# A change to a kernel

A Trainium2 kernel in Tile. Each change is traced through the code before it is run; then its result is given, and at the end why.

## The inputs

From the reference program:

~~~python
kernel_name = 'mk_xattn_seq_d4_seqx_r8_47b00c'
~~~

The reference program's inputs, by name, type and shape:

~~~text
x: float32 [16, 56, 256]
ctx_1024: float32 [16, 1500, 128]
pos_1xS: int32 [1, 56]
mask_BxS2_bk0: bool [16, 1500]
mask_BxS_ik0: int32 [16, 56]
L0_xattn_W_mem: float32 [256, 128]
L0_xattn_W_gate: float32 [256, 512]
L0_xattn_b_gate: float32 [256]
L0_xattn_norm_w: float32 [256]
L1_xattn_ln_q_g: float32 [256]
L1_xattn_ln_q_b: float32 [256]
L1_xattn_Wq: float32 [256, 1024]
L1_xattn_Wkv: float32 [128, 2048]
L1_xattn_Wo: float32 [1024, 256]
L1_xattn_attn_gate: float32 [1]
L1_xattn_ln_ff_g: float32 [256]
L1_xattn_ln_ff_b: float32 [256]
L1_xattn_W1: float32 [256, 1024]
L1_xattn_W2: float32 [1024, 256]
L1_xattn_ff_gate: float32 [1]
L2_xattn_ln_in_w: float32 [256]
L2_xattn_ln_post_attn_w: float32 [256]
L2_xattn_ln_post_cross_w: float32 [256]
L2_xattn_v_qkv: float32 [256, 768]
L2_xattn_l_qkv: float32 [256, 768]
L2_xattn_v_dense: float32 [256, 256]
L2_xattn_l_dense: float32 [256, 256]
L2_xattn_cq_w: float32 [256, 128]
L2_xattn_ckv_w: float32 [128, 256]
L2_xattn_cdense_w: float32 [128, 256]
L2_xattn_v_gate: float32 [256, 688]
L2_xattn_v_up: float32 [256, 688]
L2_xattn_v_down: float32 [688, 256]
L2_xattn_l_gate: float32 [256, 688]
L2_xattn_l_up: float32 [256, 688]
L2_xattn_l_down: float32 [688, 256]
L3_xattn_ln_q_g: float32 [256]
L3_xattn_ln_q_b: float32 [256]
L3_xattn_Wq: float32 [256, 1024]
L3_xattn_Wkv: float32 [128, 2048]
L3_xattn_Wo: float32 [1024, 256]
L3_xattn_attn_gate: float32 [1]
L3_xattn_ln_ff_g: float32 [256]
L3_xattn_ln_ff_b: float32 [256]
L3_xattn_W1: float32 [256, 1024]
L3_xattn_W2: float32 [1024, 256]
L3_xattn_ff_gate: float32 [1]
~~~

## The kernel

This version passes the check below.

~~~python
from contextlib import ExitStack
from functools import partial
import concourse.bass as bass
import concourse.tile as tile
from concourse import mybir
from concourse.masks import make_identity
from concourse._compat import with_exitstack
F32 = mybir.dt.float32
BF16 = mybir.dt.bfloat16
I32 = mybir.dt.int32
U32 = mybir.dt.uint32
U8 = mybir.dt.uint8
AF = mybir.ActivationFunctionType
ALU = mybir.AluOpType
AX = mybir.AxisListType
PSUM = bass.MemoryType.PSUM
B, N, M = 16, 56, 1500
D, DM = 256, 128
G = 4
NG = B // G
T = G * N
NT = G // 2
TP = 2 * N
NC, CP = 12, 125
H = 16
R = H * N
UW = 4 * N
FFI = 1024
I2 = 688
NF2 = 6
BIG = 1.0e30
VEC = {
    n: 2 * i
    for i, n in enumerate(
        [
            "L1_ln_q_g", "L1_ln_q_b", "L1_ln_ff_g", "L1_ln_ff_b",
            "L2_ln_in_w", "L2_ln_post_cross_w", "L2_ln_post_attn_w",
            "L3_ln_q_g", "L3_ln_q_b", "L3_ln_ff_g", "L3_ln_ff_b",
        ]
    )
}
GATE = {"L1_attn": 0, "L1_ff": 1, "L3_attn": 2, "L3_ff": 3}
@with_exitstack
def tile_kernel(ctx: ExitStack, tc: tile.TileContext, a, layers=4, groups=NG):
    nc = tc.nc
    const = ctx.enter_context(tc.tile_pool(name="const", bufs=1))
    wpool = ctx.enter_context(tc.tile_pool(name="w", bufs=4))
    kpool = ctx.enter_context(tc.tile_pool(name="ctxp", bufs=2))
    big = ctx.enter_context(tc.tile_pool(name="big", bufs=2))
    ppool = ctx.enter_context(tc.tile_pool(name="pp", bufs=3))
    spool = ctx.enter_context(tc.tile_pool(name="sums", bufs=2))
    xpool = ctx.enter_context(tc.tile_pool(name="xp", bufs=2))
    small = ctx.enter_context(tc.tile_pool(name="small", bufs=12))
    ps_s = ctx.enter_context(tc.tile_pool(name="ps_s", bufs=3, space=PSUM))
    ps_t = ctx.enter_context(tc.tile_pool(name="ps_t", bufs=1, space=PSUM))
    ps_o = ctx.enter_context(tc.tile_pool(name="ps_o", bufs=2, space=PSUM))
    ps_m = ctx.enter_context(tc.tile_pool(name="ps_m", bufs=2, space=PSUM))
    def psum(pool, tag):
        return pool.tile([128, 512], F32, tag=tag, name=tag)
    def mm():
        return psum(ps_m, "mm")
    def stat(w):
        return small.tile([128, w], F32, tag="stat", name="stat", padded_shape=[128, 16])
    def load_kt(b):
        kt = kpool.tile([DM, M], F32, tag="kt", name="kt")
        nc.sync.dma_start(kt, a["ctxT"][b])
        return kt
    def load_kv(b):
        kv = kpool.tile([CP, NC, DM], F32, tag="kv", name="kv")
        nc.sync.dma_start(kv, a["ctx"][b])
        return kv
    def room(name):
        return ppool.tile([128, NC * UW], F32, tag="x", name=name)
    def load_w(*parts, tag="w", bufs=None):
        w = wpool.tile([128, 2048], F32, tag=tag, bufs=bufs, name=tag)
        got, at = [], 0
        for src, c, f in parts:
            view = w[:, at : at + c * f].rearrange("p (c f) -> p c f", c=c)
            rows = src.shape[0]
            full = rows // 128
            nc.sync.dma_start(
                view[:, :full, :], src[: full * 128, :].rearrange("(c p) f -> p c f", p=128)
            )
            if rows % 128:
                nc.sync.dma_start(view[: rows % 128, full, :], src[full * 128 :, :])
            got.append(view)
            at += c * f
        return got
    xs = []
    for gi in range(groups):
        x = const.tile([TP, NT, D], F32, name=f"x{gi}")
        nc.sync.dma_start(x, a["x"][gi * T : (gi + 1) * T, :].rearrange("(i p) d -> p i d", p=TP))
        xs.append(x)
    ident = const.tile([128, 128], F32, name="ident")
    make_identity(nc, ident)
    hm = const.tile([128, 24], F32, name="hm")
    nc.sync.dma_start(hm, a["head_masks"])
    m_self, m_cross = hm[:, 0:8], hm[:, 8:24]
    causal = const.tile([TP, N], F32, name="causal")
    nc.sync.dma_start(causal, a["causal"])
    vecs = const.tile([128, 22], F32, name="vecs")
    nc.sync.dma_start(vecs, a["vecs"])
    gates = const.tile([128, 4], F32, name="gates")
    nc.sync.dma_start(gates, a["gates"].to_broadcast([128, 4]))
    nc.scalar.activation(gates, gates, AF.Tanh)
    nw_b = const.tile([TP, D], F32, name="nw_b")
    nc.sync.dma_start(nw_b, a["norm_w"].to_broadcast([TP, D]))
    bg_b = const.tile([TP, D], F32, name="bg_b")
    nc.sync.dma_start(bg_b, a["b_gate"].to_broadcast([TP, D]))
    eps5 = const.tile([128, 1], F32, name="eps5")
    nc.vector.memset(eps5, 1e-5)
    eps6 = const.tile([128, 1], F32, name="eps6")
    nc.vector.memset(eps6, 1e-6)
    mask8 = const.tile([CP, B, NC], U8, name="mask8")
    nc.sync.dma_start(mask8, a["mask_k"])
    mcol = const.tile([CP, B, NC], F32, name="mcol")
    nc.vector.tensor_scalar(mcol, mask8, BIG, -BIG, ALU.mult, ALU.add)
    ones = const.tile([CP, 128], F32, name="ones")
    nc.vector.memset(ones, 1.0)
    vm = const.tile([128, B, N], BF16, name="vm")
    nvm = const.tile([128, B, N], BF16, name="nvm")
    tt = room("tt").bitcast(I32)
    nc.sync.dma_start(tt[:, : B * N], a["token_types"].to_broadcast([128, B * N]))
    is1 = room("is1")
    nc.vector.tensor_scalar(is1[:, : B * N], tt[:, : B * N], 1.0, None, ALU.is_equal)
    is1v = is1[:, : B * N].rearrange("p (b n) -> p b n", b=B)
    nc.vector.memset(vm, 0.0)
    nc.vector.tensor_mul(vm[:, :, : N - 1], is1v[:, :, : N - 1], is1v[:, :, 1:])
    nc.vector.tensor_scalar(nvm, vm, -1.0, 1.0, ALU.mult, ALU.add)
    rope = const.tile([TP, 32], F32, name="rope")
    tab = const.tile([N, 33], F32, name="tab")
    nc.sync.dma_start(tab, a["rope_table"])
    posi = const.tile([N, N], I32, name="posi")
    nc.sync.dma_start(posi, a["positions"].to_broadcast([N, N]))
    posf = const.tile([N, N], F32, name="posf")
    nc.vector.tensor_copy(posf, posi)
    wrap = const.tile([N, N], F32, name="wrap")
    nc.vector.tensor_scalar(wrap, posf, 0.0, float(N), ALU.is_lt, ALU.mult)
    nc.vector.tensor_add(posf, posf, wrap)
    nc.vector.tensor_scalar(posf, posf, 0.0, float(N - 1), ALU.max, ALU.min)
    pick = const.tile([N, 2, N], F32, name="pick")
    for i in range(2):
        nc.vector.tensor_scalar(pick[:, i, :], posf, tab[:, 32:33], None, ALU.is_equal)
    rp = mm()
    nc.tensor.matmul(
        rp[:TP, :32], pick.rearrange("p i n -> p (i n)"), tab[:, 0:32], start=True, stop=True
    )
    nc.vector.tensor_copy(rope, rp[:TP, :32])
    def scalar_copy(out, in_, scale=1.0):
        nc.scalar.activation(out, in_, AF.Copy, scale=scale)
    def to_T(xn):
        p = mm()
        for c in range(2):
            for i in range(NT):
                nc.tensor.transpose(
                    p[:, c * T + i * TP : c * T + (i + 1) * TP],
                    xn[:, i, c * 128 : (c + 1) * 128],
                    ident[:TP, :TP],
                )
        return p[:, : 2 * T].rearrange("p (c t) -> p c t", c=2)
    def layernorm_T(x, g, b):
        st = stat(NT * 6)[:TP]
        mv = stat(NT * 2)[:TP]
        for i in range(NT):
            nc.vector.bn_stats(st[:, i * 6 : i * 6 + 6], x[:, i, :])
            nc.vector.bn_aggr(mv[:, i * 2 : i * 2 + 2], st[:, i * 6 : i * 6 + 6])
        rstd = stat(NT)[:TP]
        nc.scalar.activation(
            rstd, mv.rearrange("p (i s) -> p i s", s=2)[:, :, 1], AF.Sqrt, bias=eps5[:TP]
        )
        nc.vector.reciprocal(rstd, rstd)
        xn = xpool.tile([TP, NT, D], F32, tag="xn", name="xn")
        for i in range(NT):
            nc.vector.tensor_scalar(
                xn[:, i, :], x[:, i, :], mv[:, 2 * i : 2 * i + 1], rstd[:, i : i + 1],
                ALU.subtract, ALU.mult,
            )
        p = to_T(xn)
        xT = xpool.tile([128, 2, T], F32, tag="xT", bufs=5, name="xT")
        gc, bc = VEC[g], VEC[b]
        for c in range(2):
            nc.vector.tensor_scalar(
                xT[:, c, :], p[:, c, :], vecs[:, gc + c : gc + c + 1],
                vecs[:, bc + c : bc + c + 1], ALU.mult, ALU.add,
            )
        return xT
    def rms_rstd(x):
        ss = stat(NT)[:TP]
        sq = xpool.tile([TP, NT, D], F32, tag="xn", name="sq")
        for i in range(NT):
            nc.scalar.activation(sq[:, i, :], x[:, i, :], AF.Square, accum_out=ss[:, i : i + 1])
        rstd = stat(NT)[:TP]
        nc.scalar.activation(rstd, ss, AF.Sqrt, bias=eps6[:TP], scale=1.0 / D)
        nc.vector.reciprocal(rstd, rstd)
        return rstd
    def rmsnorm_T(x, w, gi, masked):
        rstd = rms_rstd(x)
        xn = xpool.tile([TP, NT, D], F32, tag="xn", name="xn")
        for i in range(NT):
            nc.vector.tensor_scalar(
                xn[:, i, :], x[:, i, :], rstd[:, i : i + 1], None, ALU.mult
            )
        p = to_T(xn)
        wc = VEC[w]
        if not masked:
            xT = xpool.tile([128, 2, T], F32, tag="xT", bufs=5, name="xT")
            for c in range(2):
                nc.vector.tensor_scalar(
                    xT[:, c, :], p[:, c, :], vecs[:, wc + c : wc + c + 1], None, ALU.mult
                )
            return xT
        out = []
        for m in (vm, nvm):
            xT = xpool.tile([128, 2, T], F32, tag="xT", bufs=5, name="xT")
            mrow = m[:, gi * G : (gi + 1) * G, :].rearrange("p b n -> p (b n)")
            for c in range(2):
                nc.vector.scalar_tensor_tensor(
                    xT[:, c, :], p[:, c, :], vecs[:, wc + c : wc + c + 1], mrow,
                    ALU.mult, ALU.mult,
                )
            out.append(xT)
        return out
    def attend(segs, kvs, out):
        w = UW // len(segs)
        x = room("x")[:CP].rearrange("p (c r) -> p c r", c=NC)
        step = 2 if w == UW else 6
        for i, (q, kt, mask) in enumerate(segs):
            for c0 in range(0, NC, step):
                sc = psum(ps_s, "sc")
                for j in range(step):
                    c = c0 + j
                    nc.tensor.matmul(
                        sc[:CP, j * w : (j + 1) * w], kt[:, c * CP : (c + 1) * CP], q,
                        start=True, stop=True,
                    )
                src = sc[:CP, : step * w].rearrange("p (c r) -> p c r", c=step)
                dst = x[:, c0 : c0 + step, i * w : (i + 1) * w]
                on_dve = (c0 // step) % 3 == 1
                if mask is None:
                    if on_dve:
                        nc.vector.tensor_copy(dst, src)
                    else:
                        scalar_copy(dst, src)
                    continue
                for j in range(step):
                    m = mask[:, c0 + j : c0 + j + 1]
                    if on_dve:
                        nc.vector.tensor_scalar(dst[:, j], src[:, j], m, None, ALU.add)
                    else:
                        nc.scalar.activation(dst[:, j], src[:, j], AF.Identity, bias=m)
        top = spool.tile([CP, 2, UW], F32, tag="top", name="top")
        nc.vector.tensor_tensor(top, x[:, 0:2], x[:, 2:4], ALU.max)
        for c in range(4, NC, 2):
            nc.vector.tensor_tensor(top, top, x[:, c : c + 2], ALU.max)
        nc.vector.tensor_tensor(top[:, 0], top[:, 0], top[:, 1], ALU.max)
        t = psum(ps_t, "t")
        for j in range(2):
            nc.tensor.transpose(
                t[:TP, j * CP : (j + 1) * CP], top[:, 0, j * TP : (j + 1) * TP], ident[:CP, :CP]
            )
        nm = stat(2)[:TP]
        nc.vector.tensor_reduce(
            nm, t[:TP, : 2 * CP].rearrange("p (j k) -> p j k", j=2), AX.X, ALU.max, negate=True
        )
        for j in range(2):
            nc.tensor.transpose(
                t[:CP, 256 + j * TP : 256 + (j + 1) * TP],
                nm[:, j : j + 1].to_broadcast([TP, CP]), ident[:TP, :TP],
            )
        low = spool.tile([CP, UW], F32, tag="low", name="low")
        scalar_copy(low, t[:CP, 256 : 256 + UW])
        for c in range(0, NC, 3):
            part = x[:, c : c + 3]
            nc.gpsimd.tensor_tensor(
                part, part, low.unsqueeze(1).to_broadcast([CP, 3, UW]), ALU.add
            )
            nc.scalar.activation(part, part, AF.Exp)
        total = spool.tile([CP, 2, UW], F32, tag="total", name="total")
        nc.gpsimd.tensor_tensor(total, x[:, 0:2], x[:, 2:4], ALU.add)
        for c in range(4, NC, 2):
            nc.gpsimd.tensor_tensor(total, total, x[:, c : c + 2], ALU.add)
        nc.gpsimd.tensor_tensor(total[:, 0], total[:, 0], total[:, 1], ALU.add)
        o = psum(ps_o, "o")
        last = None
        for i, kv in enumerate(kvs):
            for c in range(NC):
                av = nc.tensor.matmul(
                    o[:, i * w : (i + 1) * w], kv[:, c, :], x[:, c, i * w : (i + 1) * w],
                    start=(c == 0), stop=(c == NC - 1), skip_group_check=True,
                )
                if c == 0:
                    in_order(av, last)
            last = av
        den = nc.tensor.matmul(
            o[:, 256 : 256 + UW], ones, total[:, 0], start=True, stop=True, skip_group_check=True
        )
        in_order(den, last)
        rd = spool.tile([128, UW], F32, tag="rd", name="rd")
        nc.vector.reciprocal(rd, o[:, 256 : 256 + UW])
        nc.vector.tensor_tensor(out, o[:, :UW], rd, ALU.mult)
    def in_order(later, earlier):
        if earlier is not None:
            tc.add_manual_dep(
                later.ins, earlier.ins.name,
                mybir.DependencyInfo(mybir.DependencyClass.NoSync, mybir.DependencyReason.DATA),
                reason="groups of sums in a bank",
            )
    def units(qa, kt, kv, mask, ot):
        for u in range(0, R, UW):
            attend([(qa[:, u : u + UW], kt, mask)], [kv], ot[:, u : u + UW])
    def long_tile(name):
        return big.tile([128, 1920], F32, tag="qT", name=name)
    def pre0(gi):
        x = xs[gi]
        w_mem, w_memT, w_gateT = load_w(
            (a["L0_W_mem"], 2, DM), (a["L0_W_memT"], 1, D), (a["L0_W_gateT"], 4, D)
        )
        w_memT = w_memT[:, 0, :]
        p = to_T(x)
        l0 = long_tile("l0")
        hT = l0[:, : 2 * T].rearrange("p (c t) -> p c t", c=2)
        nc.vector.tensor_copy(hT, p)
        q = mm()
        for c in range(2):
            nc.tensor.matmul(q[:, :T], w_mem[:, c, :], hT[:, c, :], start=(c == 0), stop=(c == 1))
        qT = l0[:, 2 * T : 3 * T]
        scalar_copy(qT, q[:, :T], 1.0 / 16.0)
        return hT, qT, l0[:, 3 * T : 4 * T], w_memT, w_gateT
    def att0(gi, state):
        hT, qT, cT, w_memT, w_gateT = state
        segs = [
            (qT[:, b * N : (b + 1) * N], load_kt(gi * G + b), None) for b in range(G)
        ]
        attend(segs, [load_kv(gi * G + b) for b in range(G)], cT)
    def post0(gi, state):
        x = xs[gi]
        hT, qT, cT, w_memT, w_gateT = state
        mp = mm()
        for c in range(2):
            nc.tensor.matmul(
                mp[:, c * T : (c + 1) * T], w_memT[:, c * 128 : (c + 1) * 128], cT,
                start=True, stop=True,
            )
        mT = xpool.tile([128, 2, T], F32, tag="xT", bufs=5, name="mT")
        scalar_copy(mT, mp[:, : 2 * T].rearrange("p (c t) -> p c t", c=2))
        gp = mm()
        for i in range(NT):
            for f in range(4):
                src = hT if f < 2 else mT
                nc.tensor.matmul(
                    gp[:TP, i * D : (i + 1) * D], src[:, f % 2, i * TP : (i + 1) * TP],
                    w_gateT[:, f, :], start=(f == 0), stop=(f == 3),
                )
        gate = xpool.tile([TP, NT, D], F32, tag="xn", name="gate")
        for i in range(NT):
            nc.vector.tensor_add(gate[:, i, :], gp[:TP, i * D : (i + 1) * D], bg_b)
        nc.scalar.activation(gate, gate, AF.Sigmoid)
        np_ = mm()
        for i in range(NT):
            nc.tensor.matmul(
                np_[:TP, i * D : (i + 1) * D], cT[:, i * TP : (i + 1) * TP], w_memT,
                start=True, stop=True,
            )
        nc.vector.tensor_mul(
            gate, np_[:TP, : NT * D].rearrange("p (i d) -> p i d", i=NT), gate
        )
        nc.vector.tensor_add(x, x, gate)
        rstd = rms_rstd(x)
        for i in range(NT):
            nc.vector.scalar_tensor_tensor(
                x[:, i, :], x[:, i, :], rstd[:, i : i + 1], nw_b, ALU.mult, ALU.mult
            )
    heads_w = {}
    def pre13(name, gi):
        x = xs[gi]
        if name not in heads_w:
            heads_w[name] = load_w(
                (a[name + "_WkT"], 8, DM), (a[name + "_Wv"], 1, H * 64), tag="wl", bufs=1
            )
        (wq,) = load_w((a[name + "_Wq"], 2, H * 64))
        xT = layernorm_T(x, name + "_ln_q_g", name + "_ln_q_b")
        qT = long_tile("qT")[:, : 8 * T].rearrange("p (j t) -> p j t", j=8)
        for j0 in range(0, 8, 2):
            p = mm()
            for j in range(2):
                for c in range(2):
                    nc.tensor.matmul(
                        p[:, j * T : (j + 1) * T],
                        wq[:, c, (j0 + j) * 128 : (j0 + j + 1) * 128], xT[:, c, :],
                        start=(c == 0), stop=(c == 1),
                    )
            scalar_copy(
                qT[:, j0 : j0 + 2, :], p[:, : 2 * T].rearrange("p (j t) -> p j t", j=2), 0.125
            )
        return [qT, absorbed(name, qT, 0)]
    def absorbed(name, qT, pr):
        wkT = heads_w[name][0]
        tok = slice(pr * TP, (pr + 1) * TP)
        qa = big.tile([128, 2, H, N], F32, tag="qa", name="qa")
        for e in range(2):
            for j0 in range(0, 8, 4):
                p = mm()
                for j in range(4):
                    nc.tensor.matmul(
                        p[:, j * TP : (j + 1) * TP],
                        wkT[e * 64 : (e + 1) * 64, j0 + j, :],
                        qT[e * 64 : (e + 1) * 64, j0 + j, tok],
                        start=True, stop=True,
                    )
                for b in range(2):
                    src = p[:, : 4 * TP].rearrange("p (j b n) -> p b j n", b=2, n=N)[:, b]
                    dst = qa[:, b].rearrange("p (j e) n -> p e j n", e=2)[:, e, j0 : j0 + 4]
                    if b:
                        nc.vector.tensor_copy(dst, src)
                    else:
                        scalar_copy(dst, src)
        return qa
    def att13(name, gi, state):
        qT, qa = state
        wv = heads_w[name][1][:, 0, :]
        oT = big.tile([128, 8, T], F32, tag="hT", bufs=3, name="oT")
        for pr in range(NT):
            tok = slice(pr * TP, (pr + 1) * TP)
            after = absorbed(name, qT, pr + 1) if pr + 1 < NT else None
            ot = big.tile([128, 2, H, N], F32, tag="ot", name="ot")
            for b in range(2):
                bi = gi * G + pr * 2 + b
                units(
                    qa[:, b].rearrange("p h n -> p (h n)"), load_kt(bi), load_kv(bi), mcol[:, bi],
                    ot[:, b].rearrange("p h n -> p (h n)"),
                )
            for j0 in range(0, 8, 4):
                p = mm()
                for j in range(4):
                    for e in range(2):
                        h = 2 * (j0 + j) + e
                        nc.tensor.matmul(
                            p[e * 64 : (e + 1) * 64, j * TP : (j + 1) * TP],
                            wv[:, h * 64 : (h + 1) * 64], ot[:, :, h, :],
                            start=True, stop=True,
                        )
                scalar_copy(
                    oT[:, j0 : j0 + 4, tok], p[:, : 4 * TP].rearrange("p (j t) -> p j t", j=4)
                )
            qa = after
        state.append(oT)
    def post13(name, gi, state):
        x = xs[gi]
        oT = state[2]
        gc = GATE[name + "_attn"]
        (wo,) = load_w((a[name + "_Wo"], 8, D))
        p = mm()
        for i in range(NT):
            for j in range(8):
                nc.tensor.matmul(
                    p[:TP, i * D : (i + 1) * D], oT[:, j, i * TP : (i + 1) * TP], wo[:, j, :],
                    start=(j == 0), stop=(j == 7),
                )
        xf = x.rearrange("p i d -> p (i d)")
        nc.vector.scalar_tensor_tensor(
            xf, p[:TP, : NT * D], gates[:TP, gc : gc + 1], xf, ALU.mult, ALU.add
        )
        (w1,) = load_w((a[name + "_W1"], 2, FFI))
        xT = layernorm_T(x, name + "_ln_ff_g", name + "_ln_ff_b")
        hT = big.tile([128, 8, T], F32, tag="hT", bufs=3, name="hT")
        for j0 in range(0, 8, 2):
            p = mm()
            for j in range(2):
                for c in range(2):
                    nc.tensor.matmul(
                        p[:, j * T : (j + 1) * T],
                        w1[:, c, (j0 + j) * 128 : (j0 + j + 1) * 128], xT[:, c, :],
                        start=(c == 0), stop=(c == 1),
                    )
            nc.scalar.activation(
                hT[:, j0 : j0 + 2, :], p[:, : 2 * T].rearrange("p (j t) -> p j t", j=2), AF.Gelu
            )
        (w2,) = load_w((a[name + "_W2"], 8, D))
        p = mm()
        for i in range(NT):
            for j in range(8):
                nc.tensor.matmul(
                    p[:TP, i * D : (i + 1) * D], hT[:, j, i * TP : (i + 1) * TP], w2[:, j, :],
                    start=(j == 0), stop=(j == 7),
                )
        nc.vector.scalar_tensor_tensor(
            xf, p[:TP, : NT * D], gates[:TP, gc + 1 : gc + 2], xf, ALU.mult, ALU.add
        )
    def self_attention(qT, kT, vb, b, cT):
        tok = slice(b * N, (b + 1) * N)
        sp = psum(ps_s, "sc")
        tmp = room("tmp")
        qblk = tmp[:, :R].rearrange("p (c h n) -> p c h n", c=2, h=8)
        for c in range(2):
            nc.vector.tensor_tensor(
                qblk[:, c], qT[:, c, tok].unsqueeze(1).to_broadcast([128, 8, N]),
                m_self.unsqueeze(2).to_broadcast([128, 8, N]), ALU.mult,
            )
            for j in range(4):
                at = (c * 4 + j) * N
                nc.tensor.matmul(
                    sp[:TP, at : at + N],
                    qblk[:, c, 2 * j : 2 * j + 2, :].rearrange("p h n -> p (h n)"),
                    kT[:, c, tok], start=True, stop=True,
                )
        s = tmp[:TP, R : R + 8 * N].rearrange("p (j k) -> p j k", j=8)
        nc.vector.tensor_tensor(
            s, sp[:TP, : 8 * N].rearrange("p (j k) -> p j k", j=8),
            causal.unsqueeze(1).to_broadcast([TP, 8, N]), ALU.add,
        )
        mx = stat(8)[:TP]
        nc.vector.tensor_reduce(mx, s, AX.X, ALU.max)
        nc.vector.tensor_tensor(s, s, mx.unsqueeze(2).to_broadcast([TP, 8, N]), ALU.subtract)
        nc.scalar.activation(s, s, AF.Exp)
        den = stat(8)[:TP]
        nc.vector.tensor_reduce(den, s, AX.X, ALU.add)
        nc.vector.reciprocal(den, den)
        nc.vector.tensor_tensor(s, s, den.unsqueeze(2).to_broadcast([TP, 8, N]), ALU.mult)
        pt = tmp[:N, R + 8 * N : 2 * R + 8 * N].rearrange("p (c r) -> p c r", c=2)
        for c in range(2):
            t = psum(ps_s, "sc")
            for j in range(4):
                nc.tensor.transpose(
                    t[:N, j * TP : (j + 1) * TP], s[:, c * 4 + j, :], ident[:TP, :TP]
                )
            scalar_copy(pt[:, c, :], t[:N, : 4 * TP])
            o = mm()
            nc.tensor.matmul(
                o[:, : 8 * N], vb[:, c * 128 : (c + 1) * 128], pt[:, c, :], start=True, stop=True
            )
            own_heads(o[:, : 8 * N], m_self, 8, tmp[:, 2 * R + 8 * N :], cT[:, c, tok])
    def own_heads(o, m, nh, own, out):
        own = own.rearrange("p (h n) -> p h n", h=nh)
        nc.vector.tensor_tensor(
            own, o.rearrange("p (h n) -> p h n", h=nh),
            m.unsqueeze(2).to_broadcast([128, nh, N]), ALU.mult,
        )
        nc.vector.tensor_reduce(out, own.rearrange("p h n -> p n h"), AX.X, ALU.add)
    def pre2(gi):
        x = xs[gi]
        xf = x.rearrange("p i d -> p (i d)")
        (wqv,) = load_w((a["L2_v_qkv"], 2, 3 * D))
        (wql,) = load_w((a["L2_l_qkv"], 2, 3 * D))
        vd, ld, cqw, ckT, cv, cd = load_w(
            (a["L2_v_dense"], 2, D), (a["L2_l_dense"], 2, D), (a["L2_cq_w"], 2, DM),
            (a["L2_ckT"], 1, DM), (a["L2_cv"], 1, DM), (a["L2_cdense_w"], 1, D),
        )
        xe = rmsnorm_T(x, "L2_ln_in_w", gi, True)
        experts = [(xe[0], wqv, 0), (xe[0], wqv, 1), (xe[1], wql, 0), (xe[1], wql, 1)]
        l2 = long_tile("l2")
        qkT = l2[:, : 4 * T].rearrange("p (c t) -> p c t", c=4)
        for i in range(NT):
            p = mm()
            for n, (xT, w, c) in enumerate(experts):
                nc.tensor.matmul(
                    p[:TP, :512], xT[:, c, i * TP : (i + 1) * TP], w[:, c, 0:512],
                    start=(n == 0), stop=(n == 3),
                )
            pv = p[:TP, :512].rearrange("p (h d) -> p h d", d=16)
            qk = room("qk")[:TP, :1024].rearrange("p (s h d) -> p s h d", s=2, d=16)
            def tabl(lo, hi):
                return rope[:, lo:hi].unsqueeze(1).to_broadcast([TP, 32, hi - lo])
            nc.vector.tensor_tensor(qk[:, 0], pv, tabl(0, 16), ALU.mult)
            nc.vector.tensor_tensor(qk[:, 1, :, 0:8], pv[:, :, 8:16], tabl(16, 24), ALU.mult)
            nc.vector.tensor_tensor(qk[:, 1, :, 8:16], pv[:, :, 0:8], tabl(24, 32), ALU.mult)
            nc.vector.tensor_add(qk[:, 0], qk[:, 0], qk[:, 1])
            flat = qk[:, 0].rearrange("p h d -> p (h d)")
            t = psum(ps_s, "sc")
            for c in range(4):
                nc.tensor.transpose(
                    t[:, c * TP : (c + 1) * TP], flat[:, c * 128 : (c + 1) * 128], ident[:TP, :TP]
                )
            tv = t[:, : 4 * TP].rearrange("p (c n) -> p c n", c=4)
            scalar_copy(qkT[:, 0:2, i * TP : (i + 1) * TP], tv[:, 0:2, :], 0.25)
            nc.vector.tensor_copy(qkT[:, 2:4, i * TP : (i + 1) * TP], tv[:, 2:4, :])
        v = l2[:N, 4 * T : 4 * T + G * D].rearrange("p (b d) -> p b d", b=G)
        for b0 in range(0, G, 2):
            p = mm()
            for b in range(2):
                tok = slice((b0 + b) * N, (b0 + b + 1) * N)
                for n, (xT, w, c) in enumerate(experts):
                    nc.tensor.matmul(
                        p[:N, b * D : (b + 1) * D], xT[:, c, tok], w[:, c, 512:768],
                        start=(n == 0), stop=(n == 3),
                    )
            scalar_copy(v[:, b0 : b0 + 2, :], p[:N, : 2 * D].rearrange("p (b d) -> p b d", b=2))
        cT = xpool.tile([128, 2, T], F32, tag="xT", bufs=5, name="cT")
        for b in range(G):
            self_attention(qkT[:, 0:2, :], qkT[:, 2:4, :], v[:, b, :], b, cT)
        ce = long_tile("ce")[:, : 4 * T].rearrange("p (n c t) -> p n c t", n=2, c=2)
        for n, m in enumerate((vm, nvm)):
            mrow = m[:, gi * G : (gi + 1) * G, :].rearrange("p b n -> p (b n)")
            nc.vector.tensor_tensor(
                ce[:, n], cT, mrow.unsqueeze(1).to_broadcast([128, 2, T]), ALU.mult
            )
        p = mm()
        for i in range(NT):
            for n in range(2):
                for c in range(2):
                    nc.tensor.matmul(
                        p[:TP, i * D : (i + 1) * D], ce[:, n, c, i * TP : (i + 1) * TP],
                        (vd, ld)[n][:, c, :], start=(n + c == 0), stop=(n + c == 2),
                    )
        nc.vector.tensor_add(xf, xf, p[:TP, : NT * D])
        xT = rmsnorm_T(x, "L2_ln_post_cross_w", gi, False)
        p = mm()
        for c in range(2):
            nc.tensor.matmul(p[:, :T], cqw[:, c, :], xT[:, c, :], start=(c == 0), stop=(c == 1))
        cq = xpool.tile([128, 2, T], F32, tag="cq", bufs=2, name="cq")
        scalar_copy(cq[:, 0, :], p[:, :T], 8.0 ** -0.5)
        return cq, ckT, cv, cd
    def att2(gi, state):
        x = xs[gi]
        xf = x.rearrange("p i d -> p (i d)")
        cq, ckT, cv, cd = state
        ccT = cq[:, 1, :]
        for b in range(G):
            tok = slice(b * N, (b + 1) * N)
            qblk = room("cqblk")[:, :R]
            nc.vector.tensor_tensor(
                qblk.rearrange("p (h n) -> p h n", h=H),
                cq[:, 0, tok].unsqueeze(1).to_broadcast([128, H, N]),
                m_cross.unsqueeze(2).to_broadcast([128, H, N]), ALU.mult,
            )
            qo = big.tile([128, 2, R], F32, tag="qa", name="qo")
            for hf in range(2):
                half = slice(hf * (R // 2), (hf + 1) * (R // 2))
                p = mm()
                nc.tensor.matmul(p[:, : R // 2], ckT[:, 0, :], qblk[:, half], start=True, stop=True)
                scalar_copy(qo[:, 0, half], p[:, : R // 2])
            bi = gi * G + b
            units(qo[:, 0, :], load_kt(bi), load_kv(bi), None, qo[:, 1, :])
            own = room("cown")[:, :R].rearrange("p (h n) -> p h n", h=H)
            for hf in range(2):
                p = mm()
                nc.tensor.matmul(
                    p[:, : R // 2], cv[:, 0, :], qo[:, 1, hf * (R // 2) : (hf + 1) * (R // 2)],
                    start=True, stop=True,
                )
                nc.vector.tensor_tensor(
                    own[:, hf * 8 : (hf + 1) * 8, :],
                    p[:, : R // 2].rearrange("p (h n) -> p h n", h=8),
                    m_cross[:, hf * 8 : (hf + 1) * 8].unsqueeze(2).to_broadcast([128, 8, N]),
                    ALU.mult,
                )
            nc.vector.tensor_reduce(ccT[:, tok], own.rearrange("p h n -> p n h"), AX.X, ALU.add)
        p = mm()
        for i in range(NT):
            nc.tensor.matmul(
                p[:TP, i * D : (i + 1) * D], ccT[:, i * TP : (i + 1) * TP], cd[:, 0, :],
                start=True, stop=True,
            )
        nc.vector.tensor_add(xf, xf, p[:TP, : NT * D])
    def post2(gi, state):
        x = xs[gi]
        xf = x.rearrange("p i d -> p (i d)")
        xe = rmsnorm_T(x, "L2_ln_post_attn_w", gi, True)
        hs, downs = [], []
        for n, e in enumerate("vl"):
            (wg,) = load_w((a[f"L2_{e}_gate"], 2, I2))
            (wu,) = load_w((a[f"L2_{e}_up"], 2, I2))
            hT = big.tile([128, 8, T], F32, tag="hT", bufs=3, name="h2T")
            for f in range(NF2):
                cols = slice(f * 128, min(I2, (f + 1) * 128))
                w = cols.stop - cols.start
                p = mm()
                for k, wt in enumerate((wg, wu)):
                    for c in range(2):
                        nc.tensor.matmul(
                            p[:w, k * T : (k + 1) * T], wt[:, c, cols], xe[n][:, c, :],
                            start=(c == 0), stop=(c == 1),
                        )
                nc.scalar.activation(hT[:w, f, :], p[:w, :T], AF.Silu)
                nc.vector.tensor_tensor(hT[:w, f, :], p[:w, T : 2 * T], hT[:w, f, :], ALU.mult)
            hs.append(hT)
            downs.append(load_w((a[f"L2_{e}_down"], NF2, D))[0])
        p = mm()
        for i in range(NT):
            for n in range(2):
                for f in range(NF2):
                    w = min(128, I2 - f * 128)
                    nc.tensor.matmul(
                        p[:TP, i * D : (i + 1) * D], hs[n][:w, f, i * TP : (i + 1) * TP],
                        downs[n][:w, f, :],
                        start=(n + f == 0), stop=(n == 1 and f == NF2 - 1),
                    )
        nc.vector.tensor_add(xf, xf, p[:TP, : NT * D])
    parts = [(pre0, att0, post0)]
    for name in ("L1", "L3"):
        parts.append(tuple(partial(f, name) for f in (pre13, att13, post13)))
    parts.insert(2, (pre2, att2, post2))
    items = [(*parts[l], gi) for l in range(layers) for gi in range(groups)]
    states = {0: items[0][0](items[0][3])}
    for k in range(len(items) + 1):
        if k:
            _, _, post, gi = items[k - 1]
            post(gi, states.pop(k - 1))
            if k > len(items) - groups:
                nc.sync.dma_start(
                    a["out"][gi * T : (gi + 1) * T, :].rearrange("(i p) d -> p i d", p=TP), xs[gi]
                )
        if k + 1 < len(items):
            states[k + 1] = items[k + 1][0](items[k + 1][3])
        if k < len(items):
            _, att, _, gi = items[k]
            att(gi, states[k])
def constants():
    import numpy as np
    p = np.arange(128)
    head_masks = np.concatenate(
        [p[:, None] // 16 == np.arange(8), p[:, None] // 8 == np.arange(16)], axis=1
    ).astype(np.float32)
    t = np.arange(N)
    causal = np.where(t[:, None] >= t[None, :], 0.0, -BIG).astype(np.float32)
    inv = np.float32(1.0) / np.float32(10000.0) ** (np.arange(0, 16, 2, dtype=np.float32) / np.float32(16))
    freqs = np.outer(t.astype(np.float32), inv).astype(np.float32)
    c, s = np.cos(freqs), np.sin(freqs)
    table = np.concatenate([c, c, -s, s, t[:, None]], axis=1).astype(np.float32)
    return {"head_masks": head_masks, "causal": np.concatenate([causal, causal]), "rope_table": table}
def layout(i):
    import numpy as np
    i = {k: np.asarray(v) for k, v in i.items()}
    c = i["ctx_1024"]
    out = {
        "x": i["x"].reshape(B * N, D),
        "ctx": c.reshape(B, NC, CP, DM).transpose(0, 2, 1, 3),
        "ctxT": c.transpose(0, 2, 1),
        "mask_k": np.ascontiguousarray(i["mask_BxS2_bk0"]).view(np.uint8).reshape(B, NC, CP).transpose(2, 0, 1),
        "token_types": i["mask_BxS_ik0"].reshape(1, B * N),
        "positions": i["pos_1xS"],
        "norm_w": i["L0_xattn_norm_w"].reshape(1, D),
        "b_gate": i["L0_xattn_b_gate"].reshape(1, D),
        "L0_W_mem": i["L0_xattn_W_mem"],
        "L0_W_memT": i["L0_xattn_W_mem"].T,
        "L0_W_gateT": i["L0_xattn_W_gate"].T,
        "vecs": np.concatenate(
            [i[n[:2] + "_xattn" + n[2:]].reshape(2, 128) for n in VEC]
        ).T,
        "gates": np.concatenate(
            [i[n[:2] + "_xattn" + n[2:] + "_gate"] for n in GATE]
        ).reshape(1, 4),
        "L2_ckT": i["L2_xattn_ckv_w"][:, :128].T,
        "L2_cv": i["L2_xattn_ckv_w"][:, 128:],
    }
    for l in ("L1", "L3"):
        for w in ("Wq", "Wo", "W1", "W2"):
            out[f"{l}_{w}"] = i[f"{l}_xattn_{w}"]
        out[f"{l}_WkT"] = i[f"{l}_xattn_Wkv"][:, : H * 64].T
        out[f"{l}_Wv"] = i[f"{l}_xattn_Wkv"][:, H * 64 :]
    for w in (
        "v_qkv", "l_qkv", "v_dense", "l_dense", "cq_w", "cdense_w",
        "v_gate", "v_up", "v_down", "l_gate", "l_up", "l_down",
    ):
        out[f"L2_{w}"] = i[f"L2_xattn_{w}"]
    out.update(constants())
    return {k: np.ascontiguousarray(v) for k, v in out.items()}
def kernel(**inputs):
    import concourse.bacc as _bacc
    import concourse.tile as _tile
    from concourse.bass_utils import run_bass_kernel_spmd as _run
    nc = _bacc.Bacc("TRN2", target_bir_lowering=False, num_devices=1)
    arrays, args = {}, {}
    for name, v in layout(inputs).items():
        arrays[f"in_{name}"] = v
        args[name] = nc.dram_tensor(
            f"in_{name}", v.shape, mybir.dt.from_np(v.dtype), kind="ExternalInput"
        ).ap()
    args["out"] = nc.dram_tensor("out_x", (B * N, D), F32, kind="ExternalOutput").ap()
    with _tile.TileContext(nc) as tc:
        tile_kernel(tc, args)
    r = _run(nc, [arrays], core_ids=[0])
    return r.results[0]["out_x"].reshape(B, N, D)
~~~

## The check

Each version is built for the chip and then run in the instruction-level simulator with its race detector on. The run must end, and the outputs must be finite and agree with the reference within bounds. A version can fail by a data race, a semaphore race, a deadlock, NaN or inf, wrong values, a read of memory that it has not written, or a refusal by the build. The simulator fills memory that was never written with NaN and refuses most reads of bytes that still belong to an earlier tile. Tile gives a tile its slot at its first write; tiles of one tag take their slots in the order in which the code first writes them, while other ready work may be reordered; a deadlock over slots is found when the kernel is built. The race detector takes semaphore waits and drains, with what follows from them, as order. Queue order serves between TensorE's matmuls and transposes, except in the row-tile case below; on another engine it does not order a compute instruction's write after an earlier compute instruction's read, whatever the distance. It also counts as data races, when nothing orders them, two engines on one PSUM bank and 32-partition quadrant, reads included; two matmuls from different row tiles of one tiling mode into one bank and quadrant; and two Pool instructions in which different Q7 cores both read or both write the same 16 partitions, the cores being counted from each operand's start partition. A wait on an engine's compute instruction covers its earlier compute instructions. Most reads of SBUF or PSUM bytes last written under another tensor's name are refused, padding included.

## Change 1, to the kernel above

~~~diff
--- before.py
+++ after.py
@@ -220,7 +220,15 @@
                 )
             out.append(xT)
         return out
+    put_off = []
+    def settle():
+        while put_off:
+            put_off.pop(0)()
     def attend(segs, kvs, out):
+        x, total, w = weights(segs)
+        settle()
+        put_off.append(partial(weighted_sums, x, total, w, kvs, out))
+    def weights(segs):
         w = UW // len(segs)
         x = room("x")[:CP].rearrange("p (c r) -> p c r", c=NC)
         step = 2 if w == UW else 6
@@ -280,6 +288,8 @@
         for c in range(4, NC, 2):
             nc.gpsimd.tensor_tensor(total, total, x[:, c : c + 2], ALU.add)
         nc.gpsimd.tensor_tensor(total[:, 0], total[:, 0], total[:, 1], ALU.add)
+        return x, total, w
+    def weighted_sums(x, total, w, kvs, out):
         o = psum(ps_o, "o")
         last = None
         for i, kv in enumerate(kvs):
@@ -308,6 +318,8 @@
     def units(qa, kt, kv, mask, ot):
         for u in range(0, R, UW):
             attend([(qa[:, u : u + UW], kt, mask)], [kv], ot[:, u : u + UW])
+    def afterwards(f):
+        put_off.append(f)
     def long_tile(name):
         return big.tile([128, 1920], F32, tag="qT", name=name)
     def pre0(gi):
@@ -332,6 +344,7 @@
             (qT[:, b * N : (b + 1) * N], load_kt(gi * G + b), None) for b in range(G)
         ]
         attend(segs, [load_kv(gi * G + b) for b in range(G)], cT)
+        settle()
     def post0(gi, state):
         x = xs[gi]
         hT, qT, cT, w_memT, w_gateT = state
@@ -429,21 +442,22 @@
                     qa[:, b].rearrange("p h n -> p (h n)"), load_kt(bi), load_kv(bi), mcol[:, bi],
                     ot[:, b].rearrange("p h n -> p (h n)"),
                 )
-            for j0 in range(0, 8, 4):
-                p = mm()
-                for j in range(4):
-                    for e in range(2):
-                        h = 2 * (j0 + j) + e
-                        nc.tensor.matmul(
-                            p[e * 64 : (e + 1) * 64, j * TP : (j + 1) * TP],
-                            wv[:, h * 64 : (h + 1) * 64], ot[:, :, h, :],
-                            start=True, stop=True,
-                        )
-                scalar_copy(
-                    oT[:, j0 : j0 + 4, tok], p[:, : 4 * TP].rearrange("p (j t) -> p j t", j=4)
-                )
+            afterwards(partial(values, wv, ot, oT[:, :, tok]))
             qa = after
+        settle()
         state.append(oT)
+    def values(wv, ot, oT):
+        for j0 in range(0, 8, 4):
+            p = mm()
+            for j in range(4):
+                for e in range(2):
+                    h = 2 * (j0 + j) + e
+                    nc.tensor.matmul(
+                        p[e * 64 : (e + 1) * 64, j * TP : (j + 1) * TP],
+                        wv[:, h * 64 : (h + 1) * 64], ot[:, :, h, :],
+                        start=True, stop=True,
+                    )
+            scalar_copy(oT[:, j0 : j0 + 4], p[:, : 4 * TP].rearrange("p (j t) -> p j t", j=4))
     def post13(name, gi, state):
         x = xs[gi]
         oT = state[2]
@@ -609,6 +623,21 @@
         cq = xpool.tile([128, 2, T], F32, tag="cq", bufs=2, name="cq")
         scalar_copy(cq[:, 0, :], p[:, :T], 8.0 ** -0.5)
         return cq, ckT, cv, cd
+    def own_values(cv, sums, out):
+        own = room("cown")[:, :R].rearrange("p (h n) -> p h n", h=H)
+        for hf in range(2):
+            p = mm()
+            nc.tensor.matmul(
+                p[:, : R // 2], cv, sums[:, hf * (R // 2) : (hf + 1) * (R // 2)],
+                start=True, stop=True,
+            )
+            nc.vector.tensor_tensor(
+                own[:, hf * 8 : (hf + 1) * 8, :],
+                p[:, : R // 2].rearrange("p (h n) -> p h n", h=8),
+                m_cross[:, hf * 8 : (hf + 1) * 8].unsqueeze(2).to_broadcast([128, 8, N]),
+                ALU.mult,
+            )
+        nc.vector.tensor_reduce(out, own.rearrange("p h n -> p n h"), AX.X, ALU.add)
     def att2(gi, state):
         x = xs[gi]
         xf = x.rearrange("p i d -> p (i d)")
@@ -630,20 +659,8 @@
                 scalar_copy(qo[:, 0, half], p[:, : R // 2])
             bi = gi * G + b
             units(qo[:, 0, :], load_kt(bi), load_kv(bi), None, qo[:, 1, :])
-            own = room("cown")[:, :R].rearrange("p (h n) -> p h n", h=H)
-            for hf in range(2):
-                p = mm()
-                nc.tensor.matmul(
-                    p[:, : R // 2], cv[:, 0, :], qo[:, 1, hf * (R // 2) : (hf + 1) * (R // 2)],
-                    start=True, stop=True,
-                )
-                nc.vector.tensor_tensor(
-                    own[:, hf * 8 : (hf + 1) * 8, :],
-                    p[:, : R // 2].rearrange("p (h n) -> p h n", h=8),
-                    m_cross[:, hf * 8 : (hf + 1) * 8].unsqueeze(2).to_broadcast([128, 8, N]),
-                    ALU.mult,
-                )
-            nc.vector.tensor_reduce(ccT[:, tok], own.rearrange("p h n -> p n h"), AX.X, ALU.add)
+            afterwards(partial(own_values, cv[:, 0, :], qo[:, 1, :], ccT[:, tok]))
+        settle()
         p = mm()
         for i in range(NT):
             nc.tensor.matmul(
~~~

### Trace

**Step 1, the hunks in order.**
- `attend` becomes three parts: `weights(segs)`, then `settle()`, then a `weighted_sums` call appended to the list `put_off`. Tags touched: "x" (3 slots), "total", "rd" (2 each), "o" (2 banks), "kv" (2).
- `weights` ends with `return x, total, w`; `weighted_sums` takes these with `kvs` and `out`.
- `afterwards(f)` appends to `put_off`.
- `att0` gains a `settle()` at its end.
- `att13`: the value projection moves into `values`, which is put off; `settle()` follows the loop. Tags "mm" (2 banks), "ot" (2), "hT" (3).
- `own_values` takes over the head selection of `att2`. Tags "mm", "x" (as "cown"), "qa" (2, as `qo`).
- `att2` puts `own_values` off and settles after the loop.

**Step 2, order of emission.** For units u = 0, 1, 2 the code now emits W0, W1, S0, W2, S1, and so on, where W is `weights` and S is `weighted_sums`. The first `settle()` finds an empty list. Every `att` ends with a `settle()`, so `put_off` is empty before the next `post` or `pre` is emitted. In `att13` the list before the first unit of the second pair is [S of the last unit, `values`], popped from the front, so `ot` is fully written before `values` reads it. The same order holds for S(b,3) followed by `own_values(b)` in `att2`.

**Step 3, new names and shapes.** Do the closures bind the right tiles? `partial(...)` fixes `x`, `total`, `w`, `kvs`, `out`, `wv` and `ot` at the call, so the loop variables cannot shift under them. `oT[:, :, tok]` is [128, 8, 112], and `oT[:, j0 : j0 + 4]` of it is [128, 4, 112], the former destination. `cv[:, 0, :]` is [128, 128] as before. `ccT[:, tok]` is [128, 56], as before. No operand changes engine or memory.

**Step 4, the "total" and "x" tags in plain units.** Could 2 slots for `total` be too few? `total` of unit 2 is first written in W2. It needs the slot of unit 0, whose last reader is the `den` matmul in S0, emitted before W2. The line `settle()` after `weights(segs)` closes this. For "x", unit 3 needs the slot of unit 0, also last read in S0. With 3 slots there is one to spare.

**Step 5, "kv".** With b = 1, the last S of b = 0 still reads kv0 while kv1 is loaded: two tiles, two slots. kv2 needs kv0, whose last reader was put out in the `settle()` of b = 1's first unit, and it reads x, kv0 and `total`. No cycle. In `att0` the four `load_kv` calls precede one `attend`, and its sums follow directly: kv2 waits on the c-loop over kv0, as it did before the change.

**Step 6, `att13` and the "qa" tag.** The first writes run: qa0 of item k, qa0 of item k+1 (if its `pre` is `pre13`), then qa1 of item k from `absorbed(name, qT, pr + 1)`. So qa1 waits for qa0 of item k. Its readers are only the score matmuls of pair 0, in W. Meanwhile the projections of `absorbed` hold both "mm" banks, waiting to be copied. Does any W or S of pair 0 need "mm"? W uses "sc" and "t"; S uses "o". Only `values` needs it, and `values` does not read qa. Pair 0 therefore drains, qa0 is released, the copies run, and `values` gets its banks afterwards. The first S of pair 1, which first writes its `ot`, comes after. That path terminates.

**Step 7, `att2` with two free "qa" slots.** For gi = 0, 1, 2 the `pre` emitted before it is `pre2`, which makes no "qa" tile. `qo` of b = 0 and b = 1 take the two slots. `qo` of b = 2 needs `qo` of b = 0, whose last reader, `own_values(0)`, is emitted during b = 1's first unit. It needs "mm" banks after the two of b = 1's `qo` halves, and those are copied freely into the second slot. No cycle for these three.

**Step 8, `att2` for gi = 3.** How many "qa" slots remain? The items are L0: 0–3, L1: 4–7, L2: 8–11, L3: 12–15. At k = 11 the loop, before `att2`, runs `states[k + 1] = items[k + 1][0](...)`, which is `pre13("L3", 0)`. It ends in `return [qT, absorbed(name, qT, 0)]`, so one "qa" slot is written and stays held until `att13` of item 12. One slot is left for all four `qo` tiles.

Trip b = 0: `qo0` takes the remaining slot. Units 0 to 3 run; S(0,3) and `own_values(0)` stay in `put_off`.

Trip b = 1, in the code's order:
- `cqblk` is written in an "x" slot.
- Half 0: `p = mm()`, a matmul, then `scalar_copy(qo[:, 0, half], p[:, : R // 2])` into `qo1`.
- Half 1: the same with a second bank.
- W(1,0), then `settle()`: S(0,3), then `own_values(0)` with two further `p = mm()`.

`qo1` is first written by that `scalar_copy`, so it needs the slot of `qo0`. `qo0` is released after all its accessors, including the matmul of `own_values(0)` that reads `sums`, which is `qo[:, 1, :]` of b = 0.

**Step 9, can that matmul run earlier?** S(0,3) depends on nothing in trip 1 and can be pulled ahead. The matmul of `own_values(0)` writes a tile with tag "mm". Tiles of a tag are first written in code order, so its two banks are the third and fourth after the two halves of `qo1`. `ps_m` has `bufs=2`. Earlier "mm" tiles can be drained; then half 0 and half 1 of `qo1` hold both banks. Each is freed only by its copy into `qo1`.

The circle is therefore: the copy into `qo1` waits for `qo0`'s slot; `qo0`'s slot waits for the matmul of `own_values(0)`; that matmul waits for an "mm" bank; the bank waits for the copy into `qo1`. Does reordering help? Half 1's bank cannot be skipped, because the order of first writes is fixed; and even one bank of `own_values(0)` requires half 0's to be freed. Nothing else can free the second "qa" slot, since its readers lie in item 12 and its `qa` was written earlier in tag order.

Before the change, `own` of b = 0 was emitted before `qo1`, so its "mm" tiles came first and the single slot turned over. The change removed that order.

**Step 10, the remaining places.** The "x" tag in `att2` takes cqblk, x(1,0), cown(0): cqblk is freed by the two projections and x(0,3) by S(0,3), so it adds no separate cycle where two "qa" slots are free. PSUM groups: `in_order(av, last)` and `in_order(den, last)` remain within `weighted_sums`, so the accumulation order in the "o" bank is kept. `values` writes its two 64-partition halves with the same operands as before.

**Step 11, weighing.** The cycle at k = 11, b = 1 holds on every schedule and concerns slots, so it should appear while the kernel is built, before any value is computed. Nothing else traced fails earlier. The forecast is a deadlock over the slots of "qa" and "mm".

Verdict before the run: it deadlocks (chance of passing: 4 in 100).

### Result

The version deadlocked.

~~~text
DeadlockException: Deadlock detected!
Tile w_13831 (needed by I-13832, InstDMACopy from kernel.py::81) is waiting for a slot of tag 'w' (without tag= or offset=, a tile's tag is its name) of pool 'w' (bufs=4); all of that tag's slots are held by w_10738, w_13781, w_13783, w_13828.
Tile kt_13427 (needed by I-13428, InstDMACopy from kernel.py::66) is waiting for a slot of tag 'kt' (without tag= or offset=, a tile's tag is its name) of pool 'ctxp' (bufs=2); all of that tag's slots are held by kt_12801, kt_13114.
Tile qo_12794 (needed by I-12797, InstActivation from kernel.py::150) is waiting for a slot of tag 'qa' of pool 'big' (bufs=2); all of that tag's slots are held by qa_12475, qo_12506.
Tile mm_12879 (needed by I-12880, InstMatmult from kernel.py::630) is waiting for a slot of tag 'mm' (without tag= or offset=, a tile's tag is its name) of pool 'ps_m' (bufs=2); all of that tag's slots are held by mm_12795, mm_12798.
Tile kv_13429 (needed by I-13430, InstDMACopy from kernel.py::70) is waiting for a slot of tag 'kv' (without tag= or offset=, a tile's tag is its name) of pool 'ctxp' (bufs=2); all of that tag's slots are held by kv_12803, kv_13116.
If the tiles on a line above must be live at the same time, raise bufs= for their tag or give some of them another tag.
  line 786, in kernel: with _tile.TileContext(nc) as tc:
~~~

## Trying a fix

Steps 8 and 9 hold: `qo_12794` waits behind `qa_12475` and `qo_12506`; `mm_12879`, in `own_values`, waits behind `mm_12795` and `mm_12798`. Two `qo` tiles need two slots; tag "ot", equally 7168 bytes per partition with two slots, is idle throughout `att2`.

~~~diff
--- before.py
+++ after.py
@@ -652,5 +652,5 @@
                 m_cross.unsqueeze(2).to_broadcast([128, H, N]), ALU.mult,
             )
-            qo = big.tile([128, 2, R], F32, tag="qa", name="qo")
+            qo = big.tile([128, 2, R], F32, tag="ot", name="qo")
             for hf in range(2):
                 half = slice(hf * (R // 2), (hf + 1) * (R // 2))
~~~

With two "ot" slots, `qo1` is written while `own_values(0)` is pending, both "mm" banks drain, and `qo2` reuses `qo0` afterwards. The early `qa` of item 12 no longer competes. No bytes are added. `att13` settles its "ot" readers before `att2`, and `att2` before item 12. The remaining risk is a fault hidden later, in the L3 items, which repeat the slot pattern of the L1 items, or a race that only the simulator shows. Chance of passing: 88 in 100.

The patched version passed the check.

The run confirms the circle over "qa" and "mm": with only `qo`'s tag changed, every wait in the message is gone. No fault hidden later showed; the patched version was not run on a chip. The patch cures the fault for the check and keeps the put-off order whole. It gives up the separation of `qo` from `att13`'s `ot` tiles, whose two slots they now share where the layers meet.

## Why change 1 failed

The deciding rule, from the check, is that tiles of one tag are first written in code order, so the banks of a put-off `own_values` cannot go ahead of those of the next `qo`. In the kernel that passes first, `own` and its two `mm()` stood before the next `qo`. That protected the single slot left on "qa".

On a chip. The build stops while the instructions are being ordered, so no program exists and nothing reaches a chip.

The trace in hindsight. Steps 8 and 9 decided it, and they hold: the count of slots at k = 11 and the order of the "mm" banks. Step 10's claim about "x", made for two free "qa" slots, is borne out by the patched version, which gives `qo` two slots in every item and passed. The trace did not forecast the waits on w, kt and kv. They followed from the circle, since the patched version, which leaves those tags alone, passed. That run also bears out Step 6, whose path through `att13` was left as the change made it.

To carry over. When a tile's last reader is put off past the next trip's first writes, count the slots left to its tag at the worst iteration, with tiles made ahead for a later item included, and check whether that reader, or what it waits for, needs a slot of a tag whose earlier tiles are held until the first tag's slot is free.
